# A change to a kernel

A Trainium2 kernel in raw Bass. Each change is traced through the code before it is run; then its result is given, and at the end why.

## The inputs

The reference program's inputs, by name, type and shape:

~~~text
x: float32 [128, 128, 256]
adj: int32 [128, 128, 128]
L0_gnn_W: float32 [256, 256]
L0_gnn_a_src: float32 [4, 64]
L0_gnn_a_dst: float32 [4, 64]
L1_gnn_weight: float32 [3, 256, 256]
L1_gnn_w_ih: float32 [768, 256]
L1_gnn_w_hh: float32 [768, 256]
L1_gnn_b_ih: float32 [768]
L1_gnn_b_hh: float32 [768]
L2_gnn_adj: float32 [1]
L2_gnn_weight: float32 [4, 256, 256]
L2_gnn_bias: float32 [256]
L3_gnn_W: float32 [256, 256]
L3_gnn_a: float32 [1, 512]
~~~

## The kernel

This version passes the check below. Parts that the changes do not touch are left out, as marked.

~~~python
from contextlib import ExitStack
import concourse.bass as bass
from concourse import mybir
F32 = mybir.dt.float32
F32R = mybir.dt.float32r
I32 = mybir.dt.int32
ALU = mybir.AluOpType
ACT = mybir.ActivationFunctionType
AX_X, AX_XY = mybir.AxisListType.X, mybir.AxisListType.XY
P = 128
MASKED = -1.0e30
EPS = 1.0e-5
# ... lines 13 to 19 left out
SLOTS = {"light": 2, "misc": 2, "adj": 2, "x": 2, "xt": 1, "wh": 2,
# ... lines 21 to 23 left out
TAKES = {
    "pre_load": ("adj", "x", "pre_pen"), "post_load": ("adj", "post_pen", "adjf"),
    "att_xt": ("light", "xt"), "att_wh": ("light",), "att_scores": ("light",),
    "att_pt": ("light",), "att_pv": ("light",),
    "rel_adjt": ("light", "adjt"), "rel_split": ("x2s",), "rel_mask": ("mt",),
    "rel_h1": ("light", "h1"), "rel_y1": ("light", "yr"),
    "rel_rest": ("light",),
    "gru_load": ("adjg",), "gru_nodes0": ("nodes",), "gru_turn0": ("misc",),
    "gru_agg": ("misc",), "gru_turn": ("misc",), "gru_fin": ("misc", "yf"),
}
def takes(step):
    name, _, args = step
    out = list(TAKES.get(name, ()))
    if name == "att_wh" and args[2] == 0:
        out.append("wh")
    if name == "att_scores" and (args[0] == "pre" or args[2] == 0):
        out.append(args[0] + "_t")
    if name in ("att_pt", "att_pv", "att_exp"):
        out.append(args[0] + {"att_pt": "_pt", "att_pv": "_hn", "att_exp": "_y"}[name])
    if name == "gru_turn" and args[2] == 0:
        out.append("nodes")
    if name == "gru_agg" and args[2] == 0:
        out.append("agg")
    if name == "rel_norm":
        out.append("x3")
    if name == "att_norm" and args[0] == "post":
        out.append("out")
    return out
def merge(*chains):
    return [s for _, _, _, s in sorted(((k + 0.5) / len(c), n, k, s) for n, c in enumerate(chains) for k, s in enumerate(c))]
def attention_steps(kind, u, off):
    k = (kind, u)
    qs = (0, 1) if kind == "pre" else (0,)
    head = [("att_xt", off, k), None, ("att_wh", off, k + (0,)), ("att_wh", off, k + (1,))]
    soft = [("att_scores", off, k + (q,)) for q in qs] + [("att_soft", off, k), ("att_prob", off, k)]
    soft += [("att_pt", off, k + (q,)) for q in qs]
    return head, soft, [("att_pv", off, k), ("att_exp", off, k), ("att_res", off, k), ("att_norm", off, k)]
def pre_steps(off):
    parts = [attention_steps("pre", u, off) for u in range(4)]
    out = [("pre_load", off, (0,)), None] + parts[0][0]
    for u in range(4):
        _, soft, tail = parts[u]
        if u < 3:
            out += soft[:3] + [("pre_load", off, (u + 1,))] + soft[3:] + merge(tail, parts[u + 1][0])
        else:
            out += soft + tail
# ... lines 70 to 76 stand in the diff
        head, soft, tail = attention_steps("post", u, off)
        own = head + soft + tail + [("att_store", off, ("post", u))]
        out += merge(own, relational(u + 1)) if u < 3 else own
    return out
def gate_steps(b, l, off, mid):
    gates = [[(name, off, (b, l, c)) for name in ("gru_hn", "gru_rzh", "gru_r", "gru_z", "gru_in")] for c in range(2)]
    return gates[0] + [s for k in range(5) for s in mid[k] + gates[1][k:k + 1]]
def between_layers(b, l, off):
    return [[("gru_split", off, (b, l))], [("gru_turn", off, (b, l, 0))], [("gru_turn", off, (b, l, 1))], [], []]
def between_groups(b, old, new):
    out = [[] for _ in range(5)]
    if new is not None:
        out[0].append(("gru_nodes0", new, (b,)))
    if old is not None:
        out[0].append(("gru_fin", old, (b, 0)))
        out[2] += [("gru_norm", old, (b, 0)), ("gru_fin", old, (b, 1))]
        out[4].append(("gru_norm", old, (b, 1)))
    if new is not None:
        out[2].append(("gru_keep", new, (b,)))
        out[3].append(("gru_turn0", new, (b, 0)))
        out[4].append(("gru_turn0", new, (b, 1)))
    return out
def gru_steps(first, last):
    out = [("gru_load", 0, (1,))]
    for l in range(3):
        for b in range(2):
            if (l, b) == (0, 0):
                mid = between_groups(1, None if first else -1, 0)
            elif (l, b) == (2, 1):
                mid = between_groups(0, 0, None if last else 1)
                out += [] if last else [("gru_load", 1, (0,))]
            else:
                mid = between_layers(1 - b, l - 1 if b == 0 else l, 0)
            out += [("gru_agg", 0, (b, l, 0)), ("gru_agg", 0, (b, l, 1))] + gate_steps(b, l, 0, mid)
    return out
WEIGHT = {"gru_hn": 6, "gru_rzh": 12, "gru_r": 6, "gru_z": 6, "gru_in": 6, "gru_agg": 2}
def spread(main, *chains):
    total = sum(WEIGHT.get(s[0], 0) for s in main)
    extra = sorted(((k + at) / len(c) * total, n, s) for n, (c, at) in enumerate(chains) for k, s in enumerate(c) if s)
    out, time = [], 0
    for s in main:
        while extra and extra[0][0] <= time:
            out.append(extra.pop(0)[2])
        out.append(s)
        time += WEIGHT.get(s[0], 0)
    return out + [s for _, _, s in extra]
PRE_AT, POST_AT = 0.5, 0.5
def trip(first, last):
    pre = [] if last else pre_steps(1)
    post = [] if first else post_steps(-1)
    return spread(gru_steps(first, last), (pre, PRE_AT), (post, POST_AT))
def flat(lists):
    return [s for steps in lists for s in steps]
def make_segments(groups):
    start = [s for s in pre_steps(0) if s] + [("gru_load", 0, (0,))] + flat(between_groups(0, None, 0))
# ... lines 132 to 135 left out
def number_uses(segments):
    before = {r: 0 for r in SLOTS}
    for seg in segments:
        seg.uses, seg.takers = {}, {r: [] for r in SLOTS}
        count = {r: 0 for r in SLOTS}
        for s in seg.order:
            for r in takes(s):
                seg.uses[(r,) + s] = count[r]
                seg.takers[r].append(s)
                count[r] += 1
        seg.before, seg.per = dict(before), count
        for r in SLOTS:
            assert count[r] % SLOTS[r] == 0 and before[r] % SLOTS[r] == 0, r
            before[r] += count[r] * (seg.end - seg.first)
def bass_gnn_stack(nc, x, adj, L0_gnn_W, L0_gnn_a_src, L0_gnn_a_dst, L1_gnn_weight, L1_gnn_w_ih,
# ... lines 151 to 155 left out
    C = D // P
# ... lines 157 to 162 left out
    with ExitStack() as ctx:
        def sb(name, shape, dt=F32):
            return ctx.enter_context(nc.sbuf_tensor(name, shape, dt))
        def sem(name):
            return ctx.enter_context(nc.semaphore(name))
        psum = ctx.enter_context(nc.psum_tensor("psum", [P, 8, 512], F32))
# ... lines 169 to 181 left out
        with ExitStack() as early:
# ... lines 183 to 207 left out
            def _(sp):
# ... lines 209 to 231 left out
            def _(pool):
# ... lines 233 to 237 left out
            def _(pe):
# ... lines 239 to 264 left out
            def _(dve):
# ... lines 266 to 272 left out
                def split(hi, lo, src):
                    done(nc.vector.tensor_copy(hi, src))
                    done(nc.vector.tensor_tensor(lo, src, hi.bitcast(F32), ALU.subtract))
# ... lines 276 to 292 left out
                for l in range(NL):
# ... lines 294 to 298 left out
                    for hi, lo in ((wc_h[:, l], wc_l[:, l]),):
                        done(nc.vector.tensor_copy(hi, banks(4, G3)))
                        done(nc.vector.tensor_tensor(lo, banks(4, G3), hi.bitcast(F32), ALU.subtract))
# ... lines 302 to 305 left out
                for k, a in enumerate((a_src, a_dst)):
# ... lines 307 to 344 left out
        ht = [sb(f"ht{b}", [P, C, 4 * P]) for b in range(2)]
        ht_h = [sb(f"ht_h{b}", [P, C, 4 * P], F32R) for b in range(2)]
        ht_l = [sb(f"ht_l{b}", [P, C, 4 * P], F32R) for b in range(2)]
# ... lines 348 to 353 left out
        class Layer:
            def __init__(self, kind, name, heads, w_h, w_l):
# ... lines 356 to 362 left out
                self.top, self.peak, self.neg, self.sum, self.inv = (
                    sb(f"{name}_{what}", [P, 2, heads]) for what in ("top", "peak", "neg", "sum", "inv"))
# ... lines 365 to 390 left out
        s_stats, s_mom, s_eps, s_rstd = ([sem(f"{n}{i}") for i in range(4)] for n in ("stats_ready", "moments_ready", "eps_added", "rstd_ready"))
        s_x1n = [sem(f"x1n_ready{b}") for b in range(2)]
        s_x2 = [sem(f"x2_ready{b}") for b in range(2)]
        s_x1r = sem("x1r_ready")
        s_adjt_ps, s_adjt, s_mt1, s_mtr = sem("adjt_psum"), sem("adjt_ready"), sem("mask1_ready"), sem("maskr_ready")
        s_x2h, s_x2l, s_x2b = sem("x2_high"), sem("x2_low"), sem("x2_biased")
        s_h1_ps, s_h1h, s_h1l = sem("h1_psum"), sem("h1_high"), sem("h1_low")
        s_y_ps, s_rel_y = sem("rel_psum"), sem("rel_y_ready")
        s_hr_ps, s_hr, s_yr_ps, s_yr = sem("hr_psum"), sem("hr_ready"), sem("rest_psum"), sem("rest_added")
        s_x3, s_outn, s_out = sem("x3_ready"), sem("out_ready"), sem("out_stored")
        s_turn_ps, s_ht0, s_ht_h, s_ht_l = sem("turned_psum"), sem("ht_ready"), sem("ht_high"), sem("ht_low")
        s_nd_ps, s_nd_h, s_nd_l = sem("nodes_psum"), sem("nodes_high"), sem("nodes_low")
        s_ag_ps, s_ag_h, s_ag_l = sem("agg_psum"), sem("agg_high"), sem("agg_low")
        s_ph, s_pr, s_pz, s_pi = sem("hn_psum"), sem("r_psum"), sem("z_psum"), sem("in_psum")
# ... lines 405 to 410 stand in the diff
        LIGHT, MISC = psum[:, 0:2, :], psum[:, 2:4, :]
        HN_PS, R_PS, Z_PS, IN_PS = (psum[:, k, :] for k in range(4, 8))
        def nth(v, step, per, k):
            return v.g * per + (step[1] * per + k + 1)
        def chunk(v, step, b, l, c):
            return nth(v, step, 12, 4 * l + 2 * b + c)
        def ring(v, step, resource):
            k, n = v.seg.uses[(resource,) + step], SLOTS[resource]
            per = v.seg.per[resource] // n
            return k % n, v.g * per + (v.seg.before[resource] // n + k // n - v.seg.first * per)
        def rows_of_att(v, step, kind, u):
            return Y_OF[kind], ring(v, ("att_exp", step[1], (kind, u)), kind + "_y")[1]
        def rows_of_rel(v, step, u):
            return 2, ring(v, ("rel_y1", step[1], (u,)), "yr")[1]
        def rows_of_gru(v, step, b, hf):
            return 3, ring(v, ("gru_fin", step[1], (b, hf)), "yf")[1]
# ... lines 427 to 429 left out
        def stand(eng):
            eng.sem_inc(s_stood, 1)
        def last_read(resource, v, step):
            name, _, a = step
            if name.startswith("att"):
# ... lines 435 to 438 left out
                resource = resource.removeprefix(a[0] + "_")
                return {
                    ("light", "att_xt"): (L.xt_low, uth), ("light", "att_scores"): (L.masked, qth),
                    ("light", "att_pt"): (L.pt_ready, qth), ("light", "att_pv"): (L.hn_ready, uth),
                    ("light", "att_wh"): (L.wh_ready, nth(v, step, 8, 2 * u + (a[2] if len(a) > 2 else 0))),
# ... lines 444 to 446 left out
                    ("y", "att_exp"): (s_x1n[b], nth(v, step, 2, u % 2)) if a[0] == "pre" else (s_outn, uth),
                    ("out", "att_norm"): (s_out, uth * 16),
                }[resource, name]
            if name == "pre_load":
                return {"adj": (LAY["pre"].pen_ready, nth(v, step, 4, a[0])), "x": (LAY["pre"].min_ready, nth(v, step, 4, a[0])),
                        "pre_pen": (LAY["pre"].masked, nth(v, step, 8, 2 * a[0] + 1))}[resource]
            if name == "post_load":
                return {"adj": (s_adjf, nth(v, step, 4, a[0])), "adjf": (s_adjt_ps, nth(v, step, 4, a[0])),
                        "post_pen": (LAY["post"].masked, nth(v, step, 4, a[0]))}[resource]
            if name.startswith("rel"):
                u = a[0]
                return {
                    ("light", "rel_adjt"): (s_adjt, nth(v, step, 4, u)), ("adjt", "rel_adjt"): (s_mt1, nth(v, step, 4, u)),
# ... lines 460 to 473 stand in the diff
                return (s_ag_l, nth(v, step, 12, 4 * a[1] + 2 * b + a[2])) if resource == "misc" else (s_pi, chunk(v, step, b, a[1], 1))
            if name == "gru_turn":
                return (s_nd_l, nth(v, step, 12, 4 * (a[1] + 1) + 2 * b + a[2])) if resource == "misc" else \
                    (s_ag_ps, nth(v, step, 12, 4 * (a[1] + 1) + 2 * b + 1))
            assert name == "gru_fin"
            return (s_fin_y, nth(v, step, 4, 2 * b + a[1])) if resource == "misc" else (s_x2[b], nth(v, step, 2, a[1]))
        def take(eng, v, step, resource):
            seg, n = v.seg, SLOTS[resource]
            k = seg.uses[(resource,) + step]
            takers = seg.takers[resource]
            if k >= n:
                eng.wait_ge(*last_read(resource, v, takers[k - n]))
                return k % n
            earlier = [s for s in segments[:segments.index(seg)] if s.takers[resource]]
# ... lines 488 to 492 left out
            if seg.end - seg.first > 1:
# ... lines 494 to 496 left out
                if at_end and first[0] is at_end[0] and first[1] == at_end[1]:
# ... lines 498 to 512 left out
        def slot(v, step, name, args, resource):
            return v.seg.uses[(resource, name, step[1], args)] % SLOTS[resource]
        def t_slots(v, step, kind, u):
            return [(slot(v, step, "att_scores", (kind, u, q if kind == "pre" else 0), kind + "_t"), h if kind == "pre" else q, q, h)
# ... lines 517 to 521 left out
        def _(sp):
# ... lines 523 to 529 left out
            def gru_load(v, step, b):
                take(sp, v, step, "adjg")
                sp.dma_start(adj_g[:], adj[graphs(v, step, 4 * b, 4)].rearrange("g n m -> n g m")).then_inc(s_adjg, 16)
            walk(sp, {"pre_load": pre_load, "post_load": load_adj, "gru_load": gru_load})
            sp.wait_ge(s_out, 16 * 4 * GROUPS)
        @block.tensor
        def _(pe):
            mm, turn = nc.tensor.matmul, nc.tensor.transpose
            any_other = pe.value_load(others[0:1, 0:1], min_val=0, max_val=1)
            def three(dst, pairs):
                n = 3 * len(pairs)
                terms = [t for (sh, sl), (mh, ml) in pairs for t in ((sh, mh), (sh, ml), (sl, mh))]
                for k, (s, m) in enumerate(terms):
                    last = mm(dst, s, m, start=(k == 0), stop=(k == n - 1))
                return last
            def att_xt(v, step, kind, u):
                L, i = LAY[kind], take(pe, v, step, "light")
# ... lines 547 to 557 left out
            def att_wh(v, step, kind, u, q):
                L, i = LAY[kind], take(pe, v, step, "light")
# ... lines 560 to 565 left out
            def att_scores(v, step, kind, u, q):
                L, i = LAY[kind], take(pe, v, step, "light")
                w = slot(v, step, "att_wh", (kind, u, 0), "wh")
                pe.wait_ge(L.wh_ready, nth(v, step, 8, 2 * u + (q if kind == "pre" else 1)))
                cells = [(q, h) for h in range(L.heads)] if kind == "pre" else [(0, 0), (1, 0)]
                for k, (g, h) in enumerate(cells):
# ... lines 572 to 574 left out
            def att_pt(v, step, kind, u, q):
                L, i = LAY[kind], take(pe, v, step, "light")
                cells = [s for s in t_slots(v, step, kind, u) if kind == "post" or s[2] == q]
                pe.wait_ge(L.prob, nth(v, step, 8 * L.heads, 2 * L.heads * u + (L.heads * (q + 1) if kind == "pre" else 2) - 1))
                for k, (ti, at, _, _) in enumerate(cells):
                    last = turn(LIGHT[:, i, k * P:(k + 1) * P], L.scores[ti][:, at, :], ident[:])
                last.then_inc(L.pt_psum, 1)
            def att_pv(v, step, kind, u):
                L, i = LAY[kind], take(pe, v, step, "light")
                w = slot(v, step, "att_wh", (kind, u, 0), "wh")
                pe.wait_ge(L.pt_ready, nth(v, step, 4 * L.qs, L.qs * u + L.qs - 1))
                for q in range(2):
                    for h in range(L.heads):
                        pi = slot(v, step, "att_pt", (kind, u, q if kind == "pre" else 0), kind + "_pt")
# ... lines 589 to 592 left out
            def rel_adjt(v, step, u):
                i = take(pe, v, step, "light")
# ... lines 595 to 605 left out
            def rel_h1(v, step, u):
                i = take(pe, v, step, "light")
# ... lines 608 to 611 left out
            def rel_y1(v, step, u):
                i = take(pe, v, step, "light")
# ... lines 614 to 620 left out
            def rel_rest(v, step, u):
                i = take(pe, v, step, "light")
# ... lines 623 to 635 left out
            def gru_turn0(v, step, b, c):
                i = take(pe, v, step, "misc")
                pe.wait_ge(s_x1n[b], nth(v, step, 2, 1))
                for q in range(4):
                    last = turn(MISC[:, i, q * P:(q + 1) * P], x1n[b][:, q, c * P:(c + 1) * P], ident[:])
                last.then_inc(s_turn_ps, 1)
            def gru_agg(v, step, b, l, c):
                i = take(pe, v, step, "misc")
                pe.wait_ge(s_nd_h, nth(v, step, 12, 4 * l + 2 * b + 1))
                pe.wait_ge(s_nd_l, nth(v, step, 12, 4 * l + 2 * b + 1))
                if l == 0:
                    pe.wait_ge(s_edges, nth(v, step, 2, b))
                for q in range(4):
                    dst = MISC[:, i, q * P:(q + 1) * P]
                    mm(dst, hn_h[:, q, c * P:(c + 1) * P], edges[b][:, q, :], start=True, stop=False)
                    last = mm(dst, hn_l[:, q, c * P:(c + 1) * P], edges[b][:, q, :], start=False, stop=True)
                last.then_inc(s_ag_ps, 1)
            def gate_terms(rows, w_h, w_l, m_h, m_l):
                return [((w_h[:, k, rows], w_l[:, k, rows]), (m_h[:, k, :], m_l[:, k, :])) for k in range(C)]
            def rows_of(gate, c):
                return slice(gate * D + c * P, gate * D + (c + 1) * P)
            def accumulate(dst, terms, first, last_part):
                flat = [t for (sh, sl), (mh, ml) in terms for t in ((sh, mh), (sh, ml), (sl, mh))]
                for k, (s, m) in enumerate(flat):
# ... lines 660 to 667 stand in the diff
                after(pe, s_r, chunk(v, step, b, l, c) + -1)
                accumulate(R_PS, gate_terms(rows_of(0, c), whh_h, whh_l, ht_h[b], ht_l[b]), True, False)
                after(pe, s_z, chunk(v, step, b, l, c) + -1)
                accumulate(Z_PS, gate_terms(rows_of(1, c), whh_h, whh_l, ht_h[b], ht_l[b]), True, False)
            def gru_r(v, step, b, l, c):
                if c == 0:
                    pe.wait_ge(s_ag_h, nth(v, step, 12, 4 * l + 2 * b + 1))
                    pe.wait_ge(s_ag_l, nth(v, step, 12, 4 * l + 2 * b + 1))
                accumulate(R_PS, gate_terms(rows_of(0, c), wc_h[:, l], wc_l[:, l], ag_h, ag_l), False, True).then_inc(s_pr, 1)
            def gru_z(v, step, b, l, c):
                accumulate(Z_PS, gate_terms(rows_of(1, c), wc_h[:, l], wc_l[:, l], ag_h, ag_l), False, True).then_inc(s_pz, 1)
            def gru_in(v, step, b, l, c):
                after(pe, s_t2, chunk(v, step, b, l, c) + -1)
                accumulate(IN_PS, gate_terms(rows_of(2, c), wc_h[:, l], wc_l[:, l], ag_h, ag_l), True, True).then_inc(s_pi, 1)
            def turn_back(v, step, b, hf, semaphore):
                i = take(pe, v, step, "misc")
                for q in range(2):
                    for c in range(C):
                        last = turn(MISC[:, i, q * D + c * P:q * D + (c + 1) * P],
                                    ht[b][:, c, (2 * hf + q) * P:(2 * hf + q + 1) * P], ident[:])
                last.then_inc(semaphore, 1)
            def gru_turn(v, step, b, l, hf):
                pe.wait_ge(s_hnew, chunk(v, step, b, l, 1))
                turn_back(v, step, b, hf, s_nd_ps)
            def gru_fin(v, step, b, hf):
                pe.wait_ge(s_hnew, chunk(v, step, b, NL - 1, 1))
                turn_back(v, step, b, hf, s_fin_ps)
            walk(pe, {"att_xt": att_xt, "att_wh": att_wh, "att_scores": att_scores, "att_pt": att_pt, "att_pv": att_pv,
                      "rel_adjt": rel_adjt, "rel_h1": rel_h1, "rel_y1": rel_y1, "rel_rest": rel_rest,
                      "gru_turn0": gru_turn0, "gru_agg": gru_agg, "gru_hn": gru_hn, "gru_rzh": gru_rzh, "gru_r": gru_r,
                      "gru_z": gru_z, "gru_in": gru_in, "gru_turn": gru_turn, "gru_fin": gru_fin})
        @block.scalar
        def _(act):
            f = nc.scalar.activation
            any_other = act.value_load(others[0:1, 0:1], min_val=0, max_val=1)
            def att_xt(v, step, kind, u):
                L, i = LAY[kind], slot(v, step, "att_xt", (kind, u), "light")
# ... lines 705 to 707 left out
            def att_wh(v, step, kind, u, q):
                L, i = LAY[kind], slot(v, step, "att_wh", (kind, u, q), "light")
                if q == 0:
                    take(act, v, step, "wh")
                w = slot(v, step, "att_wh", (kind, u, 0), "wh")
                act.wait_ge(L.wh_psum, nth(v, step, 8, 2 * u + q))
                f(wh[w][:, q, 0:L.cols], LIGHT[:, i, 0:L.cols], ACT.Copy).then_inc(L.wh_ready, 1)
            def att_scores(v, step, kind, u, q):
                L = LAY[kind]
                w = slot(v, step, "att_wh", (kind, u, 0), "wh")
# ... lines 718 to 730 left out
            def att_pt(v, step, kind, u, q):
                if kind == "pre" and q == 1:
                    return
                L, i = LAY[kind], slot(v, step, "att_pt", (kind, u, q), "light")
# ... lines 735 to 743 left out
            def rel_adjt(v, step, u):
                i = slot(v, step, "rel_adjt", (u,), "light")
# ... lines 746 to 748 left out
            def rel_split(v, step, u):
# ... lines 750 to 753 left out
            def rel_h1(v, step, u):
                i = slot(v, step, "rel_h1", (u,), "light")
# ... lines 756 to 758 left out
            def rel_rest(v, step, u):
                i = slot(v, step, "rel_rest", (u,), "light")
# ... lines 761 to 764 left out
            def gru_turn0(v, step, b, c):
                i = slot(v, step, "gru_turn0", (b, c), "misc")
                act.wait_ge(s_turn_ps, nth(v, step, 4, 2 * b + c))
                f(ht[b][:, c, :], MISC[:, i, :], ACT.Copy).then_inc(s_ht0, 1)
            def gru_agg(v, step, b, l, c):
                i = slot(v, step, "gru_agg", (b, l, c), "misc")
                if c == 0:
                    take(act, v, step, "agg")
                act.wait_ge(s_ag_ps, nth(v, step, 12, 4 * l + 2 * b + c))
                f(ag_h[:, c, :], MISC[:, i, :], ACT.Copy).then_inc(s_ag_h, 1)
            def gru_hn(v, step, b, l, c):
                act.wait_ge(s_ph, chunk(v, step, b, l, c))
                f(g_hn[c][:], HN_PS, ACT.Identity, bias=bias_hn[:, c:c + 1]).then_inc(s_hnb, 1)
            def gru_r(v, step, b, l, c):
                act.wait_ge(s_pr, chunk(v, step, b, l, c))
                after(act, s_t1, chunk(v, step, b, l, c) + -1)
                f(g_r[:], R_PS, ACT.Tanh, bias=bias_rz[:, c:c + 1], scale=0.5).then_inc(s_r, 1)
            def gru_z(v, step, b, l, c):
                act.wait_ge(s_pz, chunk(v, step, b, l, c))
                f(g_z[c][:], Z_PS, ACT.Tanh, bias=bias_rz[:, 2 + c:3 + c], scale=0.5).then_inc(s_z, 1)
            def gru_in(v, step, b, l, c):
                act.wait_ge(s_t2, chunk(v, step, b, l, c))
                after(act, s_hnew, chunk(v, step, b, l, c) + -1)
                f(g_n[:], g_hn[c][:], ACT.Tanh, bias=bias_in[:, c:c + 1]).then_inc(s_n, 1)
            def gru_turn(v, step, b, l, hf):
                i = slot(v, step, "gru_turn", (b, l, hf), "misc")
                if hf == 0:
                    take(act, v, step, "nodes")
                act.wait_ge(s_nd_ps, nth(v, step, 8, 4 * l + 2 * b + hf))
                f(hn_h[:, 2 * hf:2 * hf + 2, :].rearrange("p q d -> p (q d)"), MISC[:, i, :], ACT.Copy).then_inc(s_nd_h, 1)
            def att_store(v, step, kind, u):
                act.wait_ge(s_outn, nth(v, step, 4, u))
                act.dma_start(out[graphs(v, step, 2 * u, 2)].rearrange("g n d -> n g d"), out_t[:]).then_inc(s_out, 16)
            walk(act, {"att_store": att_store, "att_xt": att_xt, "att_wh": att_wh, "att_scores": att_scores, "att_prob": att_prob, "att_pt": att_pt, "att_exp": att_exp,
                       "rel_adjt": rel_adjt, "rel_split": rel_split, "rel_h1": rel_h1, "rel_rest": rel_rest,
                       "gru_turn0": gru_turn0, "gru_agg": gru_agg, "gru_hn": gru_hn, "gru_r": gru_r, "gru_z": gru_z,
                       "gru_in": gru_in, "gru_turn": gru_turn})
        @block.vector
        def _(dve):
            tt, stt, ts = nc.vector.tensor_tensor, nc.vector.scalar_tensor_tensor, nc.vector.tensor_scalar
            any_other = dve.value_load(others[0:1, 0:1], min_val=0, max_val=1)
            def att_xt(v, step, kind, u):
                L, i = LAY[kind], slot(v, step, "att_xt", (kind, u), "light")
                dve.wait_ge(L.xt_high, nth(v, step, 4, u))
                tt(xt_l[:].rearrange("p c n -> p (c n)"), LIGHT[:, i, :], xt_h[:].rearrange("p c n -> p (c n)").bitcast(F32),
                   ALU.subtract).then_inc(L.xt_low, 1)
            def att_scores(v, step, kind, u, q):
                L, i = LAY[kind], slot(v, step, "att_scores", (kind, u, q), "light")
                ti = take(dve, v, step, kind + "_t")
                pi = slot(v, step, kind + "_load", (u,), kind + "_pen")
                dve.wait_ge(L.sc_psum, nth(v, step, 4 * L.qs, L.qs * u + q))
                dve.wait_ge(L.pen_ready, nth(v, step, 4, u))
                stand(dve)
                cells = [(q, h) for h in range(L.heads)] if kind == "pre" else [(0, 0), (1, 0)]
                for k, (g, h) in enumerate(cells):
# ... lines 820 to 823 left out
            def att_soft(v, step, kind, u):
                L = LAY[kind]
                w = slot(v, step, "att_wh", (kind, u, 0), "wh")
                dve.wait_ge(L.masked, nth(v, step, 4 * L.qs, L.qs * (u + 1) - 1))
                tt(L.top[:], L.top[:], wh[w][:, :, D:D + L.heads], ALU.add).then_inc(L.top_ready, 1)
                n = L.heads if kind == "pre" else 2
                for q in range(L.qs):
                    ti = slot(v, step, "att_scores", (kind, u, q), kind + "_t")
# ... lines 832 to 838 left out
            def att_pt(v, step, kind, u, q):
                if kind == "post" or q == 0:
                    return
                L, i = LAY[kind], slot(v, step, "att_pt", (kind, u, q), "light")
# ... lines 843 to 846 left out
            def att_pv(v, step, kind, u):
                L, i = LAY[kind], slot(v, step, "att_pv", (kind, u), "light")
# ... lines 849 to 854 left out
                tt(L.hn[:].rearrange("p (k f) -> p k f", k=n), LIGHT[:, i, :].rearrange("p (k f) -> p k f", k=n),
                   L.inv[:].rearrange("p q h -> p (q h)").unsqueeze(2).to_broadcast([P, n, L.f]), ALU.mult).then_inc(L.hn_ready, 1)
            def row_moments(yi, uses):
                for q in range(2):
                    nc.vector.bn_stats(stats[yi][:, q, :], y_t[yi][:, q, :]).then_inc(s_stats[yi], 1)
                for q in range(2):
                    dve.wait_ge(s_stats[yi], uses * 2 + (q + 1))
                    stand(dve)
                    nc.vector.bn_aggr(moments[yi][:, q, :], stats[yi][:, q, :]).then_inc(s_mom[yi], 1)
            def normalise(yi, uses, dst, semaphore):
                dve.wait_ge(s_rstd[yi], uses + 1)
                for q in range(2):
                    last = ts(dst[:, q, :], y_t[yi][:, q, :], moments[yi][:, q, 0:1], rstd[yi][:, q:q + 1], ALU.subtract, ALU.mult)
                last.then_inc(semaphore, 1)
            def att_res(v, step, kind, u):
                L = LAY[kind]
                dve.wait_ge(L.ex_ready, nth(v, step, 4, u))
                res = (x_in[slot(v, step, "pre_load", (u,), "x")] if kind == "pre" else x3)[:].rearrange("p q d -> p (q d)")
# ... lines 873 to 878 left out
            def att_norm(v, step, kind, u):
                yi, uses = rows_of_att(v, step, kind, u)
                if kind == "pre":
                    b, at = u // 2, 2 * (u % 2)
                    after(dve, s_turn_ps, nth(v, step, 4, 2 * b + 1) + -4)
# ... lines 884 to 889 left out
            def rel_h1(v, step, u):
                i = slot(v, step, "rel_h1", (u,), "light")
                dve.wait_ge(s_h1h, nth(v, step, 4, u))
                tt(h1_l[:].rearrange("p c n -> p (c n)"), LIGHT[:, i, :], h1_h[:].rearrange("p c n -> p (c n)").bitcast(F32),
                   ALU.subtract).then_inc(s_h1l, 1)
            def rel_y1(v, step, u):
                i = slot(v, step, "rel_y1", (u,), "light")
                take(dve, v, step, "yr")
                yi = 2
                b, at = u // 2, 2 * (u % 2)
                dve.wait_ge(s_y_ps, nth(v, step, 4, u))
                dve.wait_ge(s_x2b, nth(v, step, 4, u))
                tt(y_t[yi][:], LIGHT[:, i, :].rearrange("p (q d) -> p q d", q=2), x2[b][:, at:at + 2, :], ALU.add).then_inc(s_rel_y, 1)
            def rel_rest(v, step, u):
                i = slot(v, step, "rel_rest", (u,), "light")
                dve.wait_ge(s_rel_y, nth(v, step, 4, u))
                stand(dve)
                with dve.If(any_other > 0):
                    for r in range(2, R + 1):
                        n = nth(v, step, 4 * (R - 1), (R - 1) * u + r - 2)
                        dve.wait_ge(s_yr_ps, n)
# ... lines 911 to 916 stand in the diff
                normalise(*rows_of_rel(v, step, u), x3, s_x3)
            def gru_nodes0(v, step, b):
                take(dve, v, step, "nodes")
                dve.wait_ge(s_x1n[b], nth(v, step, 2, 1))
                nc.vector.tensor_copy(hn_h[:], x1n[b][:]).then_inc(s_nd_h, 2)
            def gru_keep(v, step, b):
                dve.wait_ge(s_x1n[b], nth(v, step, 2, 1))
# ... lines 924 to 932 stand in the diff
                tt(ag_l[:, c, :], MISC[:, i, :], ag_h[:, c, :].bitcast(F32), ALU.subtract).then_inc(s_ag_l, 1)
            def gru_r(v, step, b, l, c):
                dve.wait_ge(s_hnb, chunk(v, step, b, l, c))
                dve.wait_ge(s_r, chunk(v, step, b, l, c))
                stt(g_hn[c][:], g_r[:], 1.0, g_hn[c][:], ALU.add, ALU.mult).then_inc(s_t1, 1)
            def gru_in(v, step, b, l, c):
                n = chunk(v, step, b, l, c)
                dve.wait_ge(s_t1, n)
                dve.wait_ge(s_pi, n)
                tt(g_hn[c][:], IN_PS, g_hn[c][:], ALU.add).then_inc(s_t2, 1)
                dve.wait_ge(s_d, n)
                dve.wait_ge(s_z, n)
                stt(ht[b][:, c, :], g_z[c][:], 1.0, ht[b][:, c, :], ALU.add, ALU.mult).then_inc(s_e, 1)
                dve.wait_ge(s_e, n)
                dve.wait_ge(s_n, n)
# ... lines 948 to 954 stand in the diff
                rows = slice(2 * hf, 2 * hf + 2)
                tt(hn_l[:, rows, :].rearrange("p q d -> p (q d)"), MISC[:, i, :], hn_h[:, rows, :].rearrange("p q d -> p (q d)").bitcast(F32),
                   ALU.subtract).then_inc(s_nd_l, 1)
            def gru_fin(v, step, b, hf):
                i = slot(v, step, "gru_fin", (b, hf), "misc")
                take(dve, v, step, "yf")
                yi = 3
                dve.wait_ge(s_fin_ps, nth(v, step, 4, 2 * b + hf))
                dve.wait_ge(s_x1r, nth(v, step, 2, b))
                tt(y_t[yi][:], MISC[:, i, :].rearrange("p (q d) -> p q d", q=2), x1r[b][:, 2 * hf:2 * hf + 2, :], ALU.add).then_inc(s_fin_y, 1)
                dve.wait_ge(s_fin_y, nth(v, step, 4, 2 * b + hf))
                row_moments(*rows_of_gru(v, step, b, hf))
            def gru_norm(v, step, b, hf):
                after(dve, s_rel_y, nth(v, step, 4, 2 * b + hf) + -4)
                normalise(*rows_of_gru(v, step, b, hf), x2[b][:, 2 * hf:2 * hf + 2, :], s_x2[b])
            walk(dve, {"att_xt": att_xt, "att_scores": att_scores, "att_soft": att_soft, "att_pt": att_pt, "att_pv": att_pv,
                       "att_res": att_res, "att_norm": att_norm, "rel_h1": rel_h1, "rel_y1": rel_y1,
                       "rel_rest": rel_rest, "rel_norm": rel_norm, "gru_nodes0": gru_nodes0, "gru_turn0": gru_turn0,
                       "gru_agg": gru_agg, "gru_r": gru_r, "gru_in": gru_in, "gru_split": gru_split, "gru_turn": gru_turn,
                       "gru_fin": gru_fin, "gru_norm": gru_norm, "gru_keep": gru_keep})
        @block.gpsimd
        def _(pool):
            ts, tt = nc.gpsimd.tensor_scalar, nc.gpsimd.tensor_tensor
            any_other = pool.value_load(others[0:1, 0:1], min_val=0, max_val=1)
            nc.gpsimd.memset(mhalf[:], -0.5).then_inc(s_half, 1)
            pool.wait_ge(s_half, 1)
            def load(v, step, u, kind):
                L = LAY[kind]
                i, uses = ring(v, step, "adj")
                pi = take(pool, v, step, kind + "_pen")
                pool.wait_ge(s_adj[i], uses * 16 + 16)
                stand(pool)
                ts(L.pen[pi][:], adj_i[i][:], 0, MASKED, ALU.is_le, ALU.mult).then_inc(L.pen_ready, 1)
                if kind == "post":
                    take(pool, v, step, "adjf")
                    stand(pool)
                    nc.gpsimd.tensor_copy(adj_f[:], adj_i[i][:]).then_inc(s_adjf, 1)
            def one_over_deviation(yi, uses):
# ... lines 993 to 996 left out
                tt(rstd[yi][:], rstd[yi][:], mhalf[:], ALU.pow).then_inc(s_rstd[yi], 1)
            def rel_mask(v, step, u):
# ... lines 999 to 1002 left out
            def rel_rest(v, step, u):
# ... lines 1004 to 1010 left out
                one_over_deviation(*rows_of_rel(v, step, u))
            def rel_split(v, step, u):
                b, at = u // 2, 2 * (u % 2)
                pool.wait_ge(s_x2h, nth(v, step, 4, u))
                rows = x2[b][:, at:at + 2, :]
                tt(x2_l[:], rows, x2_h[:].bitcast(F32), ALU.subtract).then_inc(s_x2l, 1)
                pool.wait_ge(s_x2l, nth(v, step, 4, u))
                tt(rows, rows, bias_rel[:].unsqueeze(1).to_broadcast([P, 2, D]), ALU.add).then_inc(s_x2b, 1)
            def gru_load(v, step, b):
                pool.wait_ge(s_adjg, nth(v, step, 2, b) * 16)
                after(pool, s_ag_ps, nth(v, step, 12, 4 * (NL - 1) + 2 * b + 1) + -12)
                stand(pool)
                ts(edges[b][:], adj_g[:], 0, 1, ALU.is_equal, ALU.is_lt).then_inc(s_edges, 1)
# ... lines 1024 to 1037 stand in the diff
                tt(ht[b][:, c, :], ht[b][:, c, :], g_n[:], ALU.subtract).then_inc(s_d, 1)
            walk(pool, {"pre_load": lambda v, step, u: load(v, step, u, "pre"), "post_load": lambda v, step, u: load(v, step, u, "post"),
# ... lines 1040 to 1046 stand in the diff
    import numpy as _np
    import concourse.bacc as _bacc
    from concourse import mybir as _mybir
    from concourse.bass_utils import run_bass_kernel_spmd as _run
    nc = _bacc.Bacc("TRN2", target_bir_lowering=False, num_devices=1)
    arrays, args = {}, []
    for name in _INS:
        a = _np.ascontiguousarray(inputs[name])
        arrays[f"in_{name}_dram"] = a
        args.append(nc.dram_tensor(f"in_{name}_dram", a.shape, _mybir.dt.from_np(a.dtype), kind="ExternalInput").ap())
    shape = tuple(inputs["x"].shape)
    out = nc.dram_tensor("out_0_dram", shape, _mybir.dt.float32, kind="ExternalOutput").ap()
    bass_gnn_stack(nc, *args, out)
    r = _run(nc, [arrays], core_ids=[0])
    return r.results[0]["out_0_dram"]
~~~

## The check

Each version is built for the chip and then run in the instruction-level simulator with its race detector on. The run must end, and the outputs must be finite and agree with the reference within bounds. A version can fail by a data race, a semaphore race, a deadlock, NaN or inf, wrong values, a read of memory that it has not written, or a refusal by the build. The simulator fills memory that was never written with NaN and refuses most reads of bytes that still belong to an earlier tile.

## Change 1, to the kernel above

~~~diff
--- before.py
+++ after.py
@@ -70,7 +70,7 @@
     return out
 def post_steps(off):
     def relational(u):
-        names = ("rel_split", "rel_adjt", "rel_mask", "rel_h1", None, "rel_y1", "rel_rest", "rel_norm")
+        names = ("rel_split", "rel_adjt", "rel_mask", "rel_h1", None, "rel_y1", None, "rel_rest", "rel_norm")
         return [("post_load", off, (u,)), None] + [name and (name, off, (u,)) for name in names]
     out = relational(0) + [None]
     for u in range(4):
@@ -405,6 +405,7 @@
         s_hnb, s_r, s_z, s_t1, s_t2, s_n = (sem(n) for n in ("hn_biased", "r_ready", "z_ready", "rh_ready", "cand_sum", "n_ready"))
         s_d, s_e, s_hnew = sem("diff_ready"), sem("zdiff_ready"), sem("h_new")
         s_fin_ps, s_fin_y = sem("final_psum"), sem("final_y")
+        s_rested = sem("relations_added")
         s_half = sem("exponent_ready")
         s_stood = sem("waits_stood")
         block = ctx.enter_context(nc.Block())
@@ -460,14 +461,14 @@
                     ("x2s", "rel_split"): (s_h1_ps, nth(v, step, 4, u)), ("mt", "rel_mask"): (s_h1_ps, nth(v, step, 4, u)),
                     ("light", "rel_h1"): (s_h1l, nth(v, step, 4, u)), ("h1", "rel_h1"): (s_y_ps, nth(v, step, 4, u)),
                     ("light", "rel_y1"): (s_rel_y, nth(v, step, 4, u)), ("yr", "rel_y1"): (s_x3, nth(v, step, 4, u)),
-                    ("light", "rel_rest"): (s_stats[2], nth(v, step, 8, 2 * u)),
+                    ("light", "rel_rest"): (s_rested, nth(v, step, 4, u)),
                     ("x3", "rel_norm"): (LAY["post"].min_ready, nth(v, step, 4, u)),
                 }[resource, name]
             b = a[0]
             if name == "gru_load":
                 return s_edges, nth(v, step, 2, b)
             if name == "gru_turn0":
-                return s_ht0, nth(v, step, 4, 2 * b + a[1])
+                return s_ht_l, nth(v, step, 12, 2 * b + a[1])
             if name == "gru_nodes0":
                 return s_ag_ps, nth(v, step, 12, 2 * b + 1)
             if name == "gru_agg":
@@ -660,8 +661,8 @@
                     last = mm(dst, s, m, start=(first and k == 0), stop=(last_part and k == len(flat) - 1))
                 return last
             def gru_hn(v, step, b, l, c):
-                pe.wait_ge(s_ht_h, nth(v, step, 6, 2 * l + b))
-                pe.wait_ge(s_ht_l, nth(v, step, 6, 2 * l + b))
+                pe.wait_ge(s_ht_h, nth(v, step, 12, 4 * l + 2 * b + 1))
+                pe.wait_ge(s_ht_l, nth(v, step, 12, 4 * l + 2 * b + 1))
                 after(pe, s_hnb, chunk(v, step, b, l, c) + -1)
                 accumulate(HN_PS, gate_terms(rows_of(2, c), whh_h, whh_l, ht_h[b], ht_l[b]), True, True).then_inc(s_ph, 1)
             def gru_rzh(v, step, b, l, c):
@@ -911,6 +912,7 @@
                         tt(y_t[2][:], LIGHT[:, i, :].rearrange("p (q d) -> p q d", q=2), y_t[2][:], ALU.add).then_inc(s_yr, 1)
                         dve.wait_ge(s_yr, n)
                         stand(dve)
+                dve.sem_inc(s_rested, 1)
                 row_moments(*rows_of_rel(v, step, u))
             def rel_norm(v, step, u):
                 take(dve, v, step, "x3")
@@ -924,9 +926,12 @@
                 after(dve, s_fin_y, nth(v, step, 4, 2 * b + 1) + -4)
                 nc.vector.tensor_copy(x1r[b][:], x1n[b][:]).then_inc(s_x1r, 1)
             def gru_turn0(v, step, b, c):
-                if c == 1:
-                    dve.wait_ge(s_ht0, nth(v, step, 4, 2 * b + 1))
-                    nc.vector.tensor_copy(ht_h[b][:], ht[b][:]).then_inc(s_ht_h, 1)
+                i = slot(v, step, "gru_turn0", (b, c), "misc")
+                dve.wait_ge(s_turn_ps, nth(v, step, 4, 2 * b + c))
+                nc.vector.tensor_copy(ht_h[b][:, c, :], MISC[:, i, :]).then_inc(s_ht_h, 1)
+                dve.wait_ge(s_ht_h, nth(v, step, 12, 2 * b + c))
+                dve.wait_ge(s_ht0, nth(v, step, 4, 2 * b + c))
+                tt(ht_l[b][:, c, :], MISC[:, i, :], ht_h[b][:, c, :].bitcast(F32), ALU.subtract).then_inc(s_ht_l, 1)
             def gru_agg(v, step, b, l, c):
                 i = slot(v, step, "gru_agg", (b, l, c), "misc")
                 dve.wait_ge(s_ag_h, nth(v, step, 12, 4 * l + 2 * b + c))
@@ -948,7 +953,7 @@
                 stt(ht[b][:, c, :], ht[b][:, c, :], 0.5, g_n[:], ALU.mult, ALU.add).then_inc(s_hnew, 1)
             def gru_split(v, step, b, l):
                 dve.wait_ge(s_hnew, chunk(v, step, b, l, 1))
-                nc.vector.tensor_copy(ht_h[b][:], ht[b][:]).then_inc(s_ht_h, 1)
+                nc.vector.tensor_copy(ht_h[b][:], ht[b][:]).then_inc(s_ht_h, 2)
             def gru_turn(v, step, b, l, hf):
                 i = slot(v, step, "gru_turn", (b, l, hf), "misc")
                 dve.wait_ge(s_nd_h, nth(v, step, 12, 4 * (l + 1) + 2 * b + hf))
@@ -1024,14 +1029,9 @@
             def gru_nodes0(v, step, b):
                 pool.wait_ge(s_nd_h, nth(v, step, 12, 2 * b + 1))
                 tt(hn_l[:], x1n[b][:], hn_h[:].bitcast(F32), ALU.subtract).then_inc(s_nd_l, 2)
-            def low_part(v, step, b, version):
-                pool.wait_ge(s_ht_h, nth(v, step, 6, 2 * version + b))
-                tt(ht_l[b][:], ht[b][:], ht_h[b][:].bitcast(F32), ALU.subtract).then_inc(s_ht_l, 1)
-            def gru_turn0(v, step, b, c):
-                if c == 1:
-                    low_part(v, step, b, 0)
             def gru_split(v, step, b, l):
-                low_part(v, step, b, l + 1)
+                pool.wait_ge(s_ht_h, nth(v, step, 12, 4 * (l + 1) + 2 * b + 1))
+                tt(ht_l[b][:], ht[b][:], ht_h[b][:].bitcast(F32), ALU.subtract).then_inc(s_ht_l, 2)
             def gru_in(v, step, b, l, c):
                 n = chunk(v, step, b, l, c)
                 pool.wait_ge(s_n, n)
@@ -1040,7 +1040,7 @@
                         "att_res": lambda v, step, kind, u: one_over_deviation(*rows_of_att(v, step, kind, u)),
                         "gru_fin": lambda v, step, b, hf: one_over_deviation(*rows_of_gru(v, step, b, hf)),
                         "rel_mask": rel_mask, "rel_rest": rel_rest, "rel_split": rel_split, "gru_load": gru_load,
-                        "gru_nodes0": gru_nodes0, "gru_turn0": gru_turn0, "gru_split": gru_split, "gru_in": gru_in})
+                        "gru_nodes0": gru_nodes0, "gru_split": gru_split, "gru_in": gru_in})
 _INS = ["x", "adj", "L0_gnn_W", "L0_gnn_a_src", "L0_gnn_a_dst", "L1_gnn_weight", "L1_gnn_w_ih", "L1_gnn_w_hh",
         "L1_gnn_b_ih", "L1_gnn_b_hh", "L2_gnn_adj", "L2_gnn_weight", "L2_gnn_bias", "L3_gnn_W", "L3_gnn_a"]
 def kernel(**inputs):
~~~

### Trace

1. The hunks in order.
 - `post_steps`: one more `None` before `"rel_rest"`.
 - A new semaphore, `s_rested`.
 - `last_read`: the LIGHT slot of `rel_rest` is freed by `s_rested` (4 per trip), and the MISC slot of `gru_turn0` by `s_ht_l` (12 per trip).
 - PE `gru_hn`: waits on `s_ht_h` and `s_ht_l` rescaled from 6 to 12 per trip.
 - DVE `rel_rest`: `dve.sem_inc(s_rested, 1)`.
 - DVE `gru_turn0`: per chunk, a copy of MISC to `ht_h` and a subtract from MISC to `ht_l`.
 - DVE `gru_split`: increments `s_ht_h` by 2.
 - Pool: `low_part` and its `gru_turn0` go; `gru_split` waits on 12 per trip and adds 2 to `s_ht_l`.
 - Pool `walk` loses `gru_turn0`.

2. Does the added `None` break an order? `spread` filters with `if s`, so `None` only shifts positions. The relational steps keep their own sequence, and every LIGHT take still names an earlier taker in the shared list. The use counts per resource do not change, so the divisibility assert sees the same numbers. No backward wait appears in the printed lines.

3. Can `s_rested` fire before the last read of LIGHT? A sequencer increment is no completion signal, so the waits in front of it matter. Inside the `If`, each `tt(y_t[2][:], LIGHT...)` increments `s_yr`, and DVE then runs `dve.wait_ge(s_yr, n)` and `stand(dve)`. When the `If` is skipped, no DVE read of the slot occurs in it. The increment therefore follows a completed read. One increment per u gives g*4+u+1, which equals `nth(v, step, 4, u)`. Only DVE raises it. The ACT part of `rel_rest` is left out, but its product `s_hr` feeds the matmul behind `s_yr` by name. This closes.

4. Do the counts of `s_ht_h` agree? In trip g=0, `gru_turn0` gives 1 and 2 for b=0 and 3 and 4 for b=1. The splits come as (0,0), (1,0), (0,1), (1,1) and give 6, 8, 10, 12. PE waits for `4*l + 2*b + 1` plus one: 2, 4, 6, 8, 10, 12. Pool's split waits for 4*(l+1)+2*b+2, which is 6, 8, 10, 12. The next group's b=0 turn carries offset 1, giving 13 and 14. All agree.

5. `s_ht_l` now has two incrementing engines: DVE for turns, Pool for splits. Can they cross?
 - Turn (1,1) to split (0,0): Pool waits for `s_ht_h` ≥ 6, raised by a DVE copy that stands after the turn's subtract in DVE's FIFO. `row_moments` already relies on in-order DVE increments.
 - Split (1,1) to the next turn (0,0): PE's `gru_hn(1,2,0)` waits for `s_ht_l` ≥ 12 before PE reaches the new `gru_turn0`, which raises `s_turn_ps`, on which DVE waits.
 The increments are ordered in both directions.

6. Who still reads `ht_h[b]` and `ht_l[b]` when turn0 overwrites them? For b=0 the turn stands in `mid[3]` of (2,1). PE's gate matmuls for (2,0) are earlier in PE's order, and matmuls complete in program order. Pool's `split(0,1)` finished before PE passed 10. For b=1 the turn stands in (0,0), after (2,1) of the trip before. The overwrites are safe.

7. The removed Pool block held a wait on `s_ht_h`, which had implied `s_ht0`. Does Pool's `ht - g_n` in `gru_in` still follow ACT's write of `ht`? It waits for `s_n`, raised by an ACT instruction behind that copy in the FIFO. In addition PE's wait for `s_ht_l` covers DVE's `wait_ge(s_ht0, ...)`. Ordered.

8. Are the new operands legal? DVE copies fp32 PSUM to an F32R SBUF tile, as `gru_agg` does on ACT. The subtract takes one PSUM input and one SBUF input, within the limit of one PSUM tensor input. It waits for `s_ht_h` at 2b+c+1 before reading `ht_h`, so the same-engine hazard is covered.

9. Does the MISC slot get freed too early? Its readers are the ACT copy, the DVE copy and the DVE subtract. `s_ht_l` rises on the subtract, which waited for `s_ht0`. The release covers all three.

10. Can two engines be on that bank at once? Take b=1, c=0 in the first group. ACT runs `act.wait_ge(s_turn_ps, nth(v, step, 4, 2 * b + c))` and then `f(ht[b][:, c, :], MISC[:, i, :], ACT.Copy).then_inc(s_ht0, 1)`. DVE runs `dve.wait_ge(s_turn_ps, nth(v, step, 4, 2 * b + c))` and then `nc.vector.tensor_copy(ht_h[b][:, c, :], MISC[:, i, :])`. Both waits ask for 3, and PE's one increment releases both. Both read bank 2+i, all 128 partitions, all 512 columns. DVE's wait for `s_ht0` comes only after this copy, so it orders the subtract and not the copy. ACT waits on nothing from DVE here. The Trainium skill's PSUM page states that ScalarE and VectorE on one bank and quadrant at once raise a collision, reads against reads included.

11. Do the other two-reader slots behave this way? In `att_xt` DVE waits for `xt_high`, in `rel_h1` for `s_h1h`, in `gru_agg` for `s_ag_h`, in `gru_turn` for `s_nd_h`. Each lets DVE in only after ACT's read. Before the change, `gru_turn0` had one reader of MISC, ACT. The unordered pair is new and recurs at all four turns of each group.

12. Weighing: counts, releases and semaphore order hold. The one place left open is step 10, two engines released by one increment onto one PSUM bank. No printed line separates them, and the first `gru_turn0` meets it. The forecast is a bank conflict reported as a race. The remaining doubt is whether the detector counts a pair of reads.

Verdict before the run: it fails with a data race (chance of passing: 30 in 100).

### Result

The version failed with a data race.

~~~text
PsumBankConflict: PSUM bank conflict (core 0): DVE READ(psum) and the earlier Activation READ(psum) both use PSUM bank 2, partitions 0-31, and nothing orders them: the earlier instruction is Activation instruction #85 and engine DVE is only synchronized with Activation instructions through #84.
Prior Instruction I-6533 : ACT Activation wait:S[turned_psum]>=1 out=[dt.float32@ht0_set:[[1024, 128], [1, 512]]] in=[dt.float32@psum_set+1024:[[4096, 128], [1, 512]], 0, 1, 0] func=ActivationFunctionType.Copy  update:S[ht_ready]++1
Current Instruction I-8750 : DVE TensorCopy wait:S[turned_psum]>=1 out=[dt.float32r@ht_h0_set:[[1024, 128], [1, 512]]] in=[dt.float32@psum_set+1024:[[4096, 128], [1, 512]]]  update:S[ht_high]++1
~~~

## Trying a fix

Step 10 found it. Both printed instructions wait for `turned_psum` >= 1, so this is b=0, c=0 on bank 2, before the step's example of 3. DVE knows Activation through #84; the `ht0` copy is #85. `s_ht0` must precede DVE's `tensor_copy`.

~~~diff
--- before.py
+++ after.py
@@ -929,7 +929,7 @@
                 i = slot(v, step, "gru_turn0", (b, c), "misc")
                 dve.wait_ge(s_turn_ps, nth(v, step, 4, 2 * b + c))
+                dve.wait_ge(s_ht0, nth(v, step, 4, 2 * b + c))
                 nc.vector.tensor_copy(ht_h[b][:, c, :], MISC[:, i, :]).then_inc(s_ht_h, 1)
                 dve.wait_ge(s_ht_h, nth(v, step, 12, 2 * b + c))
-                dve.wait_ge(s_ht0, nth(v, step, 4, 2 * b + c))
                 tt(ht_l[b][:, c, :], MISC[:, i, :], ht_h[b][:, c, :].bitcast(F32), ALU.subtract).then_inc(s_ht_l, 1)
             def gru_agg(v, step, b, l, c):
~~~

`s_ht0` rises when the ACT copy completes, so both DVE reads now follow it on all four turns. No count changes. ACT's copy waits for `s_turn_ps` alone in the printed code, so the earlier wait closes no cycle. The release through `s_ht_l` still covers all three readers. What remains is a fault hidden behind this first one, perhaps in the two incrementing engines of `s_ht_l` or in `s_rested`; the trace's order there holds, so a pass is likely. Chance of passing: 88 in 100.

The patched version passed the check.

The run confirms that DVE's copy now follows ACT's completed read on all four turns, and that the counts still close; the patched version was not run on a chip. This cures the fault. It gives up only the overlap of the two reads, which the bank rule forbids. DVE's kept `s_turn_ps` wait is now redundant, since ACT waited for the same count.

## Why change 1 failed

Two engines may not be on one PSUM bank and quadrant at once, reads against reads included. The rule comes from the message and the Trainium skill's PSUM page. Before the change ACT alone read `MISC` in `gru_turn0`.

A run on a chip can go wrong too: the page reports error 1004 and mostly wrong data for colliding readers. Whether these two overlap in time was not run.

The trace in hindsight. The forecast was right, and step 10 decided it. Its example was a later turn; the message names the first one, as step 12 predicted.

Step 3 is false in "One increment per u gives g*4+u+1, which equals `nth(v, step, 4, u)`": in the loop post steps carry `step[1]` = -1, so with g as the trip the value is (g-1)*4+u+1. The first trip has no post steps, so the counts still agree.

Step 3 on ACT's `rel_rest`, and step 11 on ACT's reads in `att_xt` and `rel_h1`, rested on left-out lines. The result settles step 12's doubt: the detector counts a pair of reads. The patched version's pass shows that no second fault stood behind this one in the check.

To carry over. When a change brings a second engine to a PSUM bank, check that every pair of accesses by the two engines to one quadrant of it is ordered, one way or the other, by a wait on the earlier access's completion or by a draining barrier between them. Two reads conflict too, and a wait that stands only in front of a later access leaves the first one unordered.
